# Sample-conditioned mixing, then a GELU MLP with residual, by Strassen products

A Trainium2 kernel in Tile, and a series of changes to it. Each change is traced through the code, then its result is given.

The kernel multiplies each sample of `x` by the `cond_w` matrix that `cond` selects, passes the result through `inter_w` with GELU and through `output_w` with bias, and adds `x` back. Both large products are Winograd-Strassen schemes: the first has two levels, seven outer blocks (`OUTER`), each of seven inner products (`INNER`), and the second has a middle level of seven (`MID`) between them; TensorE accumulates the inner products in the PSUM tags `A`, `B` and `C`. GpSimd forms part of the weight and activation sums, VectorE forms the rest, mostly from copies that ScalarE makes in the PSUM pool `pst`, and intermediate operands go through DRAM tiles. Every step is entered with a time by `at`, and `run` issues the steps sorted by time and then by order of entry, under `tc.manual_schedule()`. Data dependences follow that issue order, and the `bufs` of each pool bound how many tiles of a tag are live together.

## The inputs

The reference program's inputs, by name, type and shape:

~~~text
x: float32 [32, 64, 1024]
itok_B_0_15: int32 [32]
L0_cond_weights: float32 [16, 64, 64]
L0_ffn_inter_w: float32 [1024, 4096]
L0_ffn_inter_b: float32 [4096]
L0_ffn_output_w: float32 [4096, 1024]
L0_ffn_output_b: float32 [1024]
~~~

## The kernel

This version passes the check below.

~~~python
from contextlib import ExitStack
import concourse.bass as bass
import concourse.tile as tile
from concourse import mybir
from concourse.bass import ts
from concourse._compat import with_exitstack
from concourse.masks import make_identity
F32 = mybir.dt.float32
I32 = mybir.dt.int32
AF = mybir.ActivationFunctionType
ALU = mybir.AluOpType
PSUM = bass.MemoryType.PSUM
DRAM = bass.MemoryType.DRAM
LEFT = {1: "11", 2: "12", 3: "s4", 4: "22", 5: "s1", 6: "s2", 7: "s3"}
RIGHT = {1: "11", 2: "21", 3: "22", 4: "t4", 5: "t1", 6: "t2", 7: "t3"}
OUTER = (1, 2, 6, 7, 4, 5, 3)
INNER = (
    (0, 1, "A", True, (0, 0)),
    (1, 2, "B", True, (0, 0)),
    (2, 5, "C", True, (1, 1)),
    (3, 6, "A", False, (0, 1)),
    (5, 3, "C", False, (0, 1)),
    (6, 7, "A", False, (1, 1)),
    (11, 4, "A", False, (1, 0)),
)
SUBS = ((0, 0), (0, 1), (1, 0), (1, 1))
STATE = {
    1: ((("X", None),), None),
    2: ((("D", "X"),), ("D", (0, 0))),
    6: ((("X", "X"),), None),
    7: ((("V", "X"),), None),
    4: ((("D", "V"),), ("D", (1, 0))),
    5: ((("V", "V"), ("X", "X")), ("V", (1, 1))),
    3: ((("X", "X"),), ("X", (0, 1))),
}
MID = (1, 2, 5, 6, 4, 7, 3)
MID_STATE = {
    1: (("X", None),),
    2: (("D", "X"),),
    5: (("Z", None),),
    6: (("X", "X"),),
    4: (("Y", "X"),),
    7: (("X", "Z"), ("Y", "Y")),
    3: (("Z", "Z"),),
}
MID_DONE = {2: (("D", (0, 0)),), 7: (("X", (1, 1)), ("Y", (1, 0))), 3: (("Z", (0, 1)),)}
MID_SUM = 6
MID_END = (1, 2, 5, 6, 7, 4, 3)
MID_STATE_END = {**MID_STATE, 7: (("E", "Z"), ("X", "X")), 4: (("X", "X"),)}
MID_DONE_END = {
    2: (("D", (0, 0)),), 7: (("E", (1, 1)),), 4: (("X", (1, 0)),), 3: (("Z", (0, 1)),),
}
@with_exitstack
def kernel_body(
    ctx: ExitStack,
    tc: tile.TileContext,
    x: bass.AP,
    cond: bass.AP,
    cond_w: bass.AP,
    inter_w: bass.AP,
    inter_b: bass.AP,
    output_w: bass.AP,
    output_b: bass.AP,
    out: bass.AP,
):
    nc = tc.nc
    P = 128
    B, C, T = x.shape
    S, _, D = cond_w.shape
    F = inter_w.shape[1]
    assert 2 * C == P and 2 * D == P
    NR = B // 2
    NH = 2
    HR = NR // NH
    NK = T // P
    KQ = NK // 2
    W = 256
    NG = F // (8 * P)
    MAXP = 1024
    dram = ctx.enter_context(tc.tile_pool(name="dram", bufs=1, space=DRAM))
    YD = {"11": 0, "21": 1, "12": 2, "22": 3, "t1": 2, "t2": 4, "t3": 5, "t4": 6}
    y1_d = [dram.tile([P, KQ, 2 * W], F32, name=f"y1_d{n}") for n in range(7)]
    y1_t1 = dram.tile([P, KQ, 2 * W], F32, name="y1_t1")
    hs_d = {
        (n, A, Bo): dram.tile([P, NH, NG, 2, W], F32, name=f"hs_d{n}{A}{Bo}")
        for n in range(7) for A in range(2) for Bo in range(2)
    }
    w2_d = {
        (n, A): dram.tile([2, P, 2, NG, W], F32, name=f"w2_d{n}{A}")
        for n in range(7) for A in range(2)
    }
    HS = {"11": 0, "12": 1, "22": 2, "s1": 3, "s2": 4, "s3": 5, "s4": 6}
    WT = {"11": 0, "21": 1, "22": 2, "t1": 3, "t2": 4, "t3": 5, "t4": 6}
    x_rows = x.rearrange("(i j) c t -> i (j c) t", j=2)
    out_rows = out.rearrange("(i j) c t -> i (j c) t", j=2)
    w1_v = inter_w.rearrange("(k p) f -> p k f", p=P)
    w2_v = output_w.rearrange("(s A a u p) n -> a A s u p n", A=2, a=2, u=2, p=P)
    table = cond_w.rearrange("s c d -> (s c) d")
    const = ctx.enter_context(tc.tile_pool(name="const", bufs=1))
    NL = 6
    b1 = const.tile([P, F // P], F32, name="b1")
    rows = const.tile([P, NR], I32, name="rows")
    wsel_l = const.tile([P, NL, D], F32, name="wsel_l")
    wpool = ctx.enter_context(tc.tile_pool(name="w", bufs=6))
    cpool = ctx.enter_context(tc.tile_pool(name="c", bufs=14))
    left1 = ctx.enter_context(ExitStack())
    misc = left1.enter_context(tc.tile_pool(name="misc", bufs=2))
    w1i = left1.enter_context(tc.tile_pool(name="w1i", bufs=8))
    yq = ctx.enter_context(tc.tile_pool(name="yq", bufs=7, side="right"))
    right1 = ctx.enter_context(ExitStack())
    yia = right1.enter_context(tc.tile_pool(name="yia", bufs=3, side="right"))
    x0 = right1.enter_context(ExitStack())
    xpool = x0.enter_context(tc.tile_pool(name="x0", bufs=6, side="right"))
    early = x0.enter_context(tc.tile_pool(name="early", bufs=1, side="right"))
    cond_sb = early.tile([P, B], I32, name="cond_sb")
    row_c = early.tile([P, NR], I32, name="row_c")
    wsel_e = early.tile([P, NR - NL, D], F32, name="wsel_e")
    pst = ctx.enter_context(tc.tile_pool(name="pst", bufs=2, space=PSUM))
    acc_pool = ctx.enter_context(tc.tile_pool(name="psacc", bufs=2, space=PSUM))
    late = {"acc": acc_pool}
    steps = []
    def at(time, fn, *args):
        steps.append((time, len(steps), fn, args))
    def run():
        for _, _, fn, args in sorted(steps, key=lambda e: e[:2]):
            fn(*args)
        steps.clear()
    def add(eng, o, a, b, sub=False):
        eng.tensor_tensor(o, a, b, ALU.subtract if sub else ALU.add)
    def cut(t):
        n = t.shape[1]
        step = min(n, max(1, MAXP // t.shape[2]))
        return [slice(i, i + step) for i in range(0, n, step)]
    def pool_add(o, a, b, sub=False):
        for c in cut(o):
            add(nc.gpsimd, o[:, c, :], a[:, c, :], b[:, c, :], sub)
    uid = [0]
    def to_psum(src, tag=None):
        uid[0] += 1
        pool = late["acc"] if tag else pst
        t = pool.tile([P, 2, W], F32, tag=tag or "t", name=f"t{uid[0]}")
        if len(src.shape) == 2:
            t = t.rearrange("p k n -> p (k n)")
        t = t[:, : src.shape[1]]
        nc.scalar.copy(t, src)
        return t
    def right_sums(time, get, gap=0.5):
        e = {}
        v = nc.vector
        def one():
            e.update(get())
            e["p"] = to_psum(e["12"])
        def two():
            add(v, e["t3"], e["22"], e["p"], sub=True)
        def three():
            add(v, e["t1"], e["p"], e["11"], sub=True)
            e["p"] = to_psum(e["11"])
        def four():
            add(v, e["t2"], e["p"], e["t3"])
            e["p"] = to_psum(e["21"])
        def five():
            add(v, e["t4"], e["p"], e["t2"], sub=True)
        for j, f in enumerate((one, two, three, four, five)):
            at(time + j * gap, f)
    def blk(q, a, b):
        return q[:, 2 * a : 2 * a + 2, ts(b, W)]
    def lblk(q, a, b):
        return blk(q, b, a)
    def start_rows():
        nc.sync.dma_start(cond_sb, cond[None, :].to_broadcast([P, B]))
        cond_v = cond_sb.rearrange("p (i j) -> p j i", j=2)
        for j in range(2):
            half = slice(j * C, (j + 1) * C)
            nc.gpsimd.iota(row_c[half, :], [[0, NR]], channel_multiplier=1)
        for j in range(2):
            half = slice(j * C, (j + 1) * C)
            nc.vector.scalar_tensor_tensor(
                rows[half, :], cond_v[half, j, :], float(C), row_c[half, :],
                op0=ALU.mult, op1=ALU.add,
            )
    def wsel(i):
        return wsel_e[:, i, :] if i < NR - NL else wsel_l[:, i - (NR - NL), :]
    def gather(i):
        nc.gpsimd.indirect_dma_start(
            out=wsel(i),
            out_offset=None,
            in_=table,
            in_offset=bass.IndirectOffsetOnAxis(ap=rows[:, i : i + 1], axis=0),
        )
    def first_rows(n):
        _, idx = nc.values_load_multi_w_load_instructions(
            cond[None, : 2 * n], engines=[mybir.EngineType.Activation],
            min_val=0, max_val=S - 1,
            skip_runtime_bounds_check_because="the reference indexes cond_w by it",
        )
        for i in range(n):
            for j in range(2):
                nc.scalar.dma_start(
                    wsel(i)[j * C : (j + 1) * C, :],
                    cond_w[bass.ds(idx[2 * i + j], 1), :, :].rearrange("s c d -> (s c) d"),
                )
    XT = {}
    NF = 2
    FIRST = (0, 1, 2, 3, 6, 7, 4, 5)
    def load_x(i):
        XT[i] = xpool.tile([P, T], F32, tag="x0", name=f"x0_{i}")
        nc.sync.dma_start(XT[i], x_rows[i])
    def warm():
        z = misc.tile([P, 2 * P], F32, tag="m8", name="zeros")
        nc.vector.memset(z, 0.0)
        t = acc_pool.tile([P, 2, W], F32, tag="A", name="warm")
        for _ in range(26):
            nc.tensor.matmul(t[:, 0, :P], z[:, :P], z[:, P:], start=True, stop=True)
    Y = {}
    Y_ORDER = ("11", "21", "t2", "t3", "t4", "12", "22")
    def new_y(a, n):
        Y[a, n] = yq.tile([P, KQ, 2 * W], F32, tag="yq", name=f"y{n}_{a}")
        if n == "12":
            Y[a, "t1"] = Y[a, n]
    YS = {}
    PY = {}
    def mix(i, tag=None):
        pool = acc_pool if tag else pst
        tiles = [
            pool.tile([P, 2, W], F32, tag=tag or "t", name=f"py{i}_{j}") for j in range(2)
        ]
        out = [t.rearrange("p a (k d) -> p (a k) d", d=D) for t in tiles]
        for k in range(NK):
            for j in range(2):
                half = slice(j * C, (j + 1) * C)
                nc.tensor.matmul(
                    out[j][:, k, :],
                    XT[i][half, ts(k, P)],
                    wsel(i)[half, :],
                    start=True,
                    stop=True,
                )
        PY[i] = out
    def mixed(i):
        a, r = divmod(i, HR)
        Bo, c = divmod(r, HR // 2)
        if a == 0:
            dests = [Y[0, f"{ko + 1}{Bo + 1}"][:, :, ts(c, P)] for ko in range(2)]
        else:
            if c % 2 == 0:
                YS[i // 2] = misc.tile([P, NK, 2 * P], F32, tag="m8", name=f"ys{i}")
            dests = [YS[i // 2][:, ts(ko, KQ), ts(c % 2, P)] for ko in range(2)]
        for ko in range(2):
            o = dests[ko].rearrange("p k (j d) -> p k j d", j=2)
            for j in range(2):
                v = PY[i][j][:, ts(ko, KQ), :]
                if ko == 0:
                    nc.scalar.copy(o[:, :, j, :], v)
                else:
                    nc.vector.tensor_copy(o[:, :, j, :], v)
    def load_later(i):
        t = misc.tile([P, 2, T], F32, tag="m8", name=f"xl{i}")
        XT[i] = t[:, 0, :]
        YS[i] = t[:, 1, :].rearrange("p (k n) -> p k n", k=NK)
        nc.sync.dma_start(XT[i], x_rows[i])
    def mixed_later(i):
        for j in range(2):
            o = YS[i][:, :, ts(j, D)]
            if j == 0:
                nc.scalar.copy(o, PY[i][j])
            else:
                nc.vector.tensor_copy(o, PY[i][j])
    def store_later(i):
        Bo, c = divmod(i - HR, HR // 2)
        for ko in range(2):
            nc.sync.dma_start(
                y1_d[YD[f"{ko + 1}{Bo + 1}"]][:, :, ts(c, P)], YS[i][:, ts(ko, KQ), :]
            )
    def store_y1(i):
        r = i - HR
        Bo, c = divmod(r, HR // 2)
        for ko in range(2):
            nc.sync.dma_start(
                y1_d[YD[f"{ko + 1}{Bo + 1}"]][:, :, ts(c // 2, 2 * P)],
                YS[i // 2][:, ts(ko, KQ), :],
            )
    def end_mix():
        x0.close()
        late["yib"] = right1.enter_context(
            tc.tile_pool(name="yib", bufs=3, side="right", reuse_waits="tile")
        )
    def outer_y0(a, b):
        return lambda: {
            n: blk(Y[0, n], a, b)
            for n in ("11", "12", "21", "22", "t1", "t2", "t3", "t4")
        }
    def load_piece(k, e):
        raw = misc.tile([P, 4, 2 * W], F32, tag="m8", name=f"yr{k}")
        for j, n in enumerate(("11", "12", "21", "22")):
            nc.sync.dma_start(raw[:, j, :], y1_d[YD[n]][:, k, :])
            e[n] = raw[:, j, :]
    def piece_targets(k, e):
        t = misc.tile([P, 4, 2 * W], F32, tag="m8", name=f"yt{k}")
        e["t1"] = e["12"]
        for j, n in enumerate(("t2", "t3", "t4")):
            e[n] = t[:, j, :]
        return e
    def store_piece(k, e):
        for n in ("t1", "t2", "t3", "t4"):
            d = y1_t1 if n == "t1" else y1_d[YD[n]]
            nc.sync.dma_start(d[:, k, :], e[n])
    def load_y1(n):
        new_y(1, n)
        d = y1_t1 if n == "12" else y1_d[YD[n]]
        nc.sync.dma_start(Y[1, n], d)
    YI = {}
    def inner_y(a, p):
        q = Y[a, RIGHT[p]]
        pool = yia if p in (1, 2) else late["yib"]
        t = lambda n: pool.tile([P, 2, W], F32, tag=f"yi{p}", name=f"y{n}_{a}_{p}")
        t1 = blk(q, 0, 1)
        if (a, p) == (0, 1):
            t1 = cpool.tile([P, 2, W], F32, tag="c", name="yi1_0_1")
        YI[a, p] = {
            "11": blk(q, 0, 0),
            "21": blk(q, 1, 0),
            "22": blk(q, 1, 1),
            "12": blk(q, 0, 1),
            "t1": t1,
            "t2": t("i2"),
            "t3": t("i3"),
            "t4": t("i4"),
        }
        return YI[a, p]
    W1 = {}
    def load_w1(it, n):
        s = it % NG
        a, b = int(n[0]) - 1, int(n[1]) - 1
        t = wpool.tile([P, KQ, 4 * P], F32, tag="w", name=f"w{n}_{it}")
        nc.sync.dma_start(t, w1_v[:, ts(b, KQ), ts(2 * s + a, 4 * P)])
        W1[it, n] = t
    def outer_w1(it, n):
        l11, l12, l21, l22 = (W1[it, m] for m in ("11", "12", "21", "22"))
        if n in ("s3", "s2"):
            W1[it, n] = wpool.tile([P, KQ, 4 * P], F32, tag="w", name=f"w{n}_{it}")
        if n == "s3":
            pool_add(W1[it, n], l11, l21, sub=True)
        elif n == "s1":
            pool_add(l21, l21, l22)
            W1[it, n] = l21
        elif n == "s2":
            pool_add(W1[it, n], l21, l11, sub=True)
        else:
            pool_add(l12, l12, W1[it, "s2"], sub=True)
            W1[it, n] = l12
    WI = {}
    def inner_w1(it, p):
        q = W1[it, LEFT[p]]
        t = lambda n: w1i.tile([P, 2, W], F32, tag="w1i", name=f"w{n}_{it}_{p}")
        s1 = t("i1") if p in (1, 2, 6) else lblk(q, 1, 0)
        s3, s2, s4 = t("i3"), t("i2"), t("i4")
        if p in (1, 2, 6):
            pool_add(s1, lblk(q, 1, 0), lblk(q, 1, 1))
            pool_add(s2, s1, lblk(q, 0, 0), sub=True)
            pool_add(s4, lblk(q, 0, 1), s2, sub=True)
            pool_add(s3, lblk(q, 0, 0), lblk(q, 1, 0), sub=True)
        else:
            pool_add(s3, lblk(q, 0, 0), lblk(q, 1, 0), sub=True)
            pool_add(s1, lblk(q, 1, 0), lblk(q, 1, 1))
            pool_add(s2, s1, lblk(q, 0, 0), sub=True)
            pool_add(s4, lblk(q, 0, 1), s2, sub=True)
        WI[it, p] = {
            "11": lblk(q, 0, 0),
            "12": lblk(q, 0, 1),
            "22": lblk(q, 1, 1),
            "s1": s1,
            "s2": s2,
            "s3": s3,
            "s4": s4,
        }
    def y_block(a, p, r):
        q = Y[a, RIGHT[p]]
        return {"11": blk(q, 0, 0), "21": blk(q, 1, 0)}.get(r) if r in ("11", "21") else YI[a, p][r]
    def w1_block(it, p, l):
        q = W1[it, LEFT[p]]
        return {"11": lblk(q, 0, 0), "12": lblk(q, 0, 1)}.get(l) if l in ("11", "12") else WI[it, p][l]
    LAST = 7 * NH * NG - 1
    state = {}
    accs = {}
    touched = set()
    def product(blkno, q, nm, mm, operands):
        _, p, bank, start, _ = q
        if start:
            accs[blkno, bank] = late["acc"].tile(
                [P, 2, W], F32, tag=bank, name=f"{nm}{bank}{blkno}"
            )
        mm(accs[blkno, bank], *operands(LEFT[p], RIGHT[p]), start)
    def read(blkno, key, q, nm):
        _, p, bank, _, sub = q
        acc = accs[blkno, bank]
        for tgt, src in STATE[key[1]][0]:
            first = (blkno, tgt, sub) not in touched
            touched.add((blkno, tgt, sub))
            if first and src != tgt:
                t = cpool.tile([P, 2, W], F32, tag="c", name=f"{nm}{tgt}{blkno}_{sub[0]}{sub[1]}")
                if src is None:
                    nc.scalar.copy(t, acc)
                else:
                    add(nc.vector, t, acc, state[src, sub])
                state[tgt, sub] = t
            else:
                t = state[tgt, sub]
                add(nc.vector, t, acc, t)
    def plan_block(base, unit, blkno, key, nm, mm, operands):
        last = {}
        for q in INNER:
            slot = q[0]
            if blkno == LAST and slot == 11:
                slot = 7.5
            if blkno == 0 and slot < 2:
                slot += t0 - 2
            at(base + slot * unit, product, blkno, q, nm, mm, operands)
            at(base + (slot + 1) * unit, read, blkno, key, q, nm)
            last[q[4]] = base + (slot + 1) * unit
        return last
    def mm1(acc, lt, rt, start):
        for u in range(2):
            for k in range(2):
                nc.tensor.matmul(
                    acc[:, u, :],
                    lt[:, k, ts(u, P)],
                    rt[:, k, :],
                    start=start and u == 0 and k == 0,
                    stop=k == 1,
                    skip_group_check=True,
                )
    def mm3(acc, wl, hr, start):
        for k in range(NG):
            nc.tensor.matmul(
                acc, wl[:, k, :], hr[:, k, :], start=start and k == 0, stop=k == NG - 1,
                skip_group_check=True,
            )
    H = {}
    def gelu(it, fin, sub):
        s = it % NG
        t = state[fin[0], sub]
        H[it, fin, sub] = t
        for u in range(2):
            f = 8 * s + 4 * fin[1][0] + 2 * sub[0] + u
            nc.scalar.activation(
                t[:, u, :], t[:, u, :], AF.Gelu_apprx_tanh, bias=b1[:, f : f + 1]
            )
    S1 = {}
    def inner_s1_copy(it, fin, sub):
        S1[it, fin, sub] = to_psum(H[it, fin, sub][:, 1, :], "C")
    def inner_s1(it, fin, sub):
        t = H[it, fin, sub]
        add(nc.vector, t[:, 0, :], S1[it, fin, sub], t[:, 0, :])
    def store_h(it, fin, n):
        a, s = divmod(it, NG)
        A, Bo = fin[1]
        nc.sync.dma_start(hs_d[HS[n], A, Bo][:, a, s, :, :], H[it, fin, n])
    def hidden(base, it, fin):
        v = nc.vector
        subs = {"11": (0, 0), "12": (1, 0), "21": (0, 1), "22": (1, 1)}
        e = {}
        def get(n):
            H[it, fin, n] = e[n] = H[it, fin, subs[n]]
        def new(n):
            H[it, fin, n] = e[n] = cpool.tile(
                [P, 2, W], F32, tag="c", name=f"h{n}_{it}_{fin[1][0]}{fin[1][1]}"
            )
        def do_gelu(n):
            gelu(it, fin, subs[n])
            get(n)
        def a1():
            e["p"] = to_psum(e["21"])
        def a2():
            new("s3")
            add(v, e["s3"], e["11"], e["p"], sub=True)
        def a3():
            add(v, e["21"], e["p"], e["22"])
            H[it, fin, "s1"] = e["s1"] = e["21"]
            e["p"] = to_psum(e["11"])
        def a4():
            new("s2")
            add(v, e["s2"], e["s1"], e["p"], sub=True)
        def a5():
            e["p"] = to_psum(e["12"])
            new("s4")
        def a6():
            add(v, e["s4"], e["p"], e["s2"], sub=True)
        for n, t in (("11", 2.9), ("21", 6.9), ("22", 7.9), ("12", 12.9)):
            at(base + t, do_gelu, n)
            if it >= NG:
                at(base + t + 0.01, inner_s1_copy, it, fin, subs[n])
                at(base + t + 0.45, inner_s1, it, fin, subs[n])
        at(base + 8.3, a1)
        at(base + 9.3, a2)
        at(base + 9.6, a3)
        at(base + 10.6, a4)
        at(base + 13.4, a5)
        at(base + 14.4, a6)
        for n, t in (
            ("11", 4.2), ("22", 9.2), ("s3", 10.5), ("s1", 11), ("s2", 12), ("12", 14.2), ("s4", 15.6),
        ):
            at(base + t, store_h, it, fin, n)
    def load_w2(piece, e):
        s, A, u = piece
        t = misc.tile([P, 2, 2, 2 * W], F32, tag="m8", name=f"w2p_{s}{A}{u}")
        for a in range(2):
            nc.sync.dma_start(
                t[:, a, :, :], w2_v[a, A, s, u].rearrange("p (b n) -> p b n", b=2)
            )
            for b in range(2):
                e[f"{a + 1}{b + 1}"] = t[:, a, b, :]
        e["raw"] = t
    def early_t1(piece, e):
        s, A, u = piece
        if u == 0:
            v = e["raw"].rearrange("p a b (q z m) -> p (a b q) z m", z=2, m=P)
            pool_add(v[:, :, 1, :], v[:, :, 1, :], v[:, :, 0, :], sub=True)
        if A == 0:
            v = e["raw"].rearrange("p a b (z n) -> p (a b) z n", z=2)
            pool_add(v[:, :, 1, :], v[:, :, 1, :], v[:, :, 0, :], sub=True)
    def w2_targets(piece, e):
        s, A, u = piece
        t = misc.tile([P, 4, 2 * W], F32, tag="m8", name=f"w2t_{s}{A}{u}")
        e["t1"] = e["12"]
        for j, n in enumerate(("t2", "t3", "t4")):
            e[n] = t[:, j, :]
        return e
    def store_w2(piece, e, names):
        s, A, u = piece
        for n in names:
            nc.sync.dma_start(
                w2_d[WT[n], A][:, :, u, s, :].rearrange("q p n -> p q n"),
                e[n].rearrange("p (q n) -> p q n", q=2),
            )
    at(-61, warm)
    at(-60, start_rows)
    order = FIRST + (8, 9)
    at(-60, first_rows, NF)
    for j, i in enumerate(order[NF:]):
        at(-50 + 0.1 * j, gather, i)
    for n in Y_ORDER:
        at(-45, new_y, 0, n)
    MIX = 1.06
    NB = 3
    t0 = 2 - (len(order) - NB) * MIX
    M_AT = {i: t0 + (j - NB) * MIX - (2 if j < NB else 0) for j, i in enumerate(order)}
    for j, i in enumerate(order):
        t = M_AT[i]
        at(-40 + 0.1 * j if j < 6 else M_AT[order[j - 6]] + MIX + 0.45, load_x, i)
        at(t, mix, i, "CB"[j % 2])
        at(t + MIX + 0.3, mixed, i)
    at(M_AT[9] + MIX + 1, store_y1, 8)
    at(-39.85, load_w1, 0, "11")
    for j, n in enumerate(("12", "21", "22")):
        at(M_AT[order[3]] + MIX + 0.5 + 0.1 * j, load_w1, 0, n)
    at(-1, lambda: nc.sync.dma_start(b1, inter_b.rearrange("(f p) -> p f", p=P)))
    at(M_AT[9] + MIX + 0.42, end_mix)
    right_sums(M_AT[3] + MIX + 0.5, lambda: inner_y(0, 1))
    ty = M_AT[7] + MIX + 0.8
    for j, (n, b) in enumerate(((0, 1), (1, 1), (0, 0))):
        right_sums(ty + 2.3 * j, outer_y0(n, b))
    right_sums(ty + 6.9, lambda: inner_y(0, 2))
    right_sums(ty + 9.2, outer_y0(1, 0))
    for j, p in enumerate((6, 7, 4, 5, 3)):
        right_sums(7 * (j + 2) - (3.6 if p == 6 else 4.5), lambda p=p: inner_y(0, p))
    later = (12.5, 14.3, 21.8, 26.2, 33, 46.6)
    for j, t in enumerate(later):
        i = NR - NL + j
        at(7.5 + 3 * j, gather, i)
        at(max(t - 6, later[j - 2] + 3.3 if j > 1 else 2), load_later, i)
        at(t, mix, i)
        at(t + 1.4, mixed_later, i)
        at(t + 3.2, store_later, i)
    nit = NH * NG
    W_AT = {
        1: -5, "s3": -1.5, "s1": 1.2, 2: 4, "s2": 7, 6: 10, 7: 13, "s4": 18.2,
        4: 21, 5: 24, 3: 27,
    }
    W_LOAD = {"11": 13, "12": 27, "21": 34, "22": 41}
    w2_pieces = [(s, A, u) for s in range(NG) for A in range(2) for u in range(2)]
    for it in range(nit):
        a, s = divmod(it, NG)
        b0 = 49 * it
        if it > 0:
            for n, t in W_LOAD.items():
                at(b0 - 49 + t, load_w1, it, n)
        for n, t in W_AT.items():
            if it == 0:
                t = {1: -10, 2: -3.5, "s3": -3, "s1": -2}.get(n, t)
            if isinstance(n, str):
                at(b0 + t, outer_w1, it, n)
            else:
                at(b0 + t, inner_w1, it, n)
        for o, p in enumerate(OUTER):
            b = b0 + 7 * o
            plan_block(
                b, 1, 7 * it + o, (it, p), "f", mm1,
                lambda l, r, it=it, p=p, a=a: (w1_block(it, p, l), y_block(a, p, r)),
            )
            fin = STATE[p][1]
            if fin is not None:
                hidden(b, it, fin)
            if it == NG:
                at(b - 49 + 13, load_y1, Y_ORDER[o])
                right_sums(b - 49 + 20, lambda p=p: inner_y(1, p), gap=0.8)
        pieces = []
        if it == 1:
            for k in range(KQ):
                e = {}
                t = b0 + 5 + 10.8 * k
                at(t, load_piece, k, e)
                right_sums(t + 5, lambda k=k, e=e: piece_targets(k, e), gap=0.8)
                at(t + 10.5, store_piece, k, e)
        elif it >= 2:
            n = -(-len(w2_pieces) // (nit - 2))
            for j in range(n):
                i = (it - 2) * n + j
                if i < len(w2_pieces):
                    e = {}
                    t = b0 + 9.5 + 14 * j
                    pc = w2_pieces[i]
                    at(t - 6, load_w2, pc, e)
                    at(t - 2.5, early_t1, pc, e)
                    at(t + 0.6, store_w2, pc, e, ("11", "21", "22"))
                    right_sums(t, lambda pc=pc, e=e: w2_targets(pc, e), gap=0.8)
                    at(t + 5, store_w2, pc, e, ("t1", "t2", "t3", "t4"))
    end1 = 49 * nit
    at(end1 + 0.6, left1.close)
    at(end1 + 0.61, right1.close)
    def open2():
        def pool(name, bufs, **kw):
            return ctx.enter_context(
                tc.tile_pool(name=name, bufs=bufs, reuse_waits="tile", **kw)
            )
        late["wi2"] = pool("wi2", 6)
        late["hi2"] = pool("hi2", 5)
        late["c2"] = pool("c2", 16, side="right")
        late["xb"] = pool("xb", 4, side="right")
        k2 = pool("k2", 1, side="right")
        late["b2"] = k2.tile([P, T // P], F32, name="b2")
        late["ident"] = k2.tile([P, P], F32, name="ident")
    at(end1 + 0.62, open2)
    at(end1 + 9, lambda: nc.sync.dma_start(late["b2"], output_b.rearrange("(c p) -> p c", p=P)))
    at(end1 + 20, lambda: make_identity(nc, late["ident"]))
    HT, WM, HI2, WI2 = {}, {}, {}, {}
    BLK = {"11": (0, 0), "12": (0, 1), "21": (1, 0), "22": (1, 1)}
    def load_h(o, n, t):
        Bo, A = BLK[n]
        pool, tag = (wpool, "w") if (n, t) == ("21", 1) else (yq, "yq")
        h = pool.tile([P, NG, 2, W], F32, tag=tag, name=f"h{n}_{o}_{t}")
        nc.sync.dma_start(h, hs_d[HS[LEFT[OUTER[o]]], A, Bo][:, t])
        HT[o, n, t] = h
    def load_w(o, n):
        A, n1 = BLK["12" if n == "t1" else n]
        t = wpool.tile([P, 2, NG, W], F32, tag="w", name=f"v{n}_{o}")
        nc.sync.dma_start(t, w2_d[WT[RIGHT[OUTER[o]]], A][n1])
        WM[o, n] = t
    def flat(t):
        return t.rearrange("p a b n -> p (a b) n")
    def mid_h(o, n, t):
        h = {m: HT.get((o, m, t)) for m in ("11", "12", "21", "22", "s1", "s2")}
        a, b, sub, dst = {
            "s1": ("21", "22", False, "21"),
            "s2": ("s1", "11", True, "11"),
            "s4": ("12", "s2", True, "12"),
        }[n]
        pool_add(flat(h[dst]), flat(h[a]), flat(h[b]), sub)
        HT[o, n, t] = h[dst]
    def mid_s3(time, o, t):
        e = {}
        def one(k):
            if k == 0:
                pool, tag = (wpool, "w") if (o, t) == (6, 1) else (yq, "yq")
                HT[o, "s3", t] = pool.tile([P, NG, 2, W], F32, tag=tag, name=f"hs3_{o}_{t}")
            e[k] = to_psum(HT[o, "s2", t][:, k])
        def two(k):
            add(nc.vector, HT[o, "s3", t][:, k], HT[o, "22", t][:, k], e[k], sub=True)
        for k in range(NG):
            at(time + 0.8 * k, one, k)
            at(time + 0.8 * k + 0.6, two, k)
    def mid_w(o, n):
        w = {m: WM.get((o, m)) for m in ("11", "21", "22", "t1", "t2")}
        if n == "t2":
            dst = wpool.tile([P, 2, NG, W], F32, tag="w", name=f"v{n}_{o}")
            a, b = w["22"], w["t1"]
        else:
            a, b, dst = {
                "t3": (w["t2"], w["11"], w["11"]),
                "t4": (w["21"], w["t2"], w["21"]),
            }[n]
        pool_add(flat(dst), flat(a), flat(b), sub=True)
        WM[o, n] = dst
    def hin(o, q, n):
        m = LEFT[q]
        if n in ("11", "12"):
            return HT[o, m, 0][:, :, BLK[n][1], :]
        if n in ("s1", "22"):
            return HT[o, m, 1][:, :, int(n == "22"), :]
        return HI2[o, q, n]
    def win(o, q, n):
        m = RIGHT[q]
        if n in ("t2", "t3", "t4"):
            return WI2[o, q, n]
        r, c = BLK["12" if n == "t1" else n]
        return WM[o, m][:, r, :, ts(c, P)]
    def inner_w2(o, q):
        for n, a, b in (("t2", "22", "t1"), ("t3", "t2", "11"), ("t4", "21", "t2")):
            WI2[o, q, n] = late["wi2"].tile([P, NG, P], F32, tag="wi2", name=f"w{n}_{o}{q}")
            pool_add(WI2[o, q, n], win(o, q, a), win(o, q, b), sub=True)
    def inner_h2(time, o, q):
        e = {}
        half = lambda n, k: hin(o, q, n)[:, ts(k, 2), :]
        def new(n, k):
            if k == 0:
                HI2[o, q, n] = late["hi2"].tile([P, NG, W], F32, tag="hi2", name=f"h{n}_{o}{q}")
        def copy(n, k):
            e[n, k] = to_psum(half(n, k))
        def sub(n, a, b, k):
            new(n, k)
            add(nc.vector, half(n, k), half(a, k), e[b, k], sub=True)
        for k in range(2):
            t = time + 0.9 * k
            at(t, copy, "11", k)
            at(t + 0.6, sub, "s2", "s1", "11", k)
            at(t + 1.1, copy, "s2", k)
            at(t + 1.9, sub, "s4", "12", "s2", k)
            at(t + 2.2, sub, "s3", "22", "s2", k)
    def mids(o):
        return MID_END if o == 6 else MID
    MS = {}
    OS = {}
    b2c = lambda n2, n1, n0: late["b2"][:, 4 * n2 + 2 * n1 + n0 : 4 * n2 + 2 * n1 + n0 + 1]
    acc3, seen = {}, set()
    def product3(o, i, r):
        _, p, bank, start, _ = r
        q = mids(o)[i]
        if start:
            acc3[o, i, bank] = late["acc"].tile(
                [P, 2, W], F32, tag=bank, name=f"z{bank}{o}{i}"
            )[:, 0, :]
        mm3(acc3[o, i, bank], win(o, q, RIGHT[p]), hin(o, q, LEFT[p]), start)
    def pair(o, n, t):
        if (o, n, t) not in MS:
            pool, tag = (late["c2"], "c2") if OUTER[o] in (1, 7) else (cpool, "c")
            MS[o, n, t] = pool.tile([P, 2, W], F32, tag=tag, name=f"m{n}{o}{t}")
        return MS[o, n, t]
    def read3(o, i, r):
        _, _, bank, _, (t, n0) = r
        q = mids(o)[i]
        acc = acc3[o, i, bank]
        for tgt, src in (MID_STATE_END if o == 6 else MID_STATE)[q]:
            first = (o, i, tgt, t, n0) not in seen
            seen.add((o, i, tgt, t, n0))
            m = pair(o, tgt, t)[:, n0, :]
            if first and src is None:
                nc.scalar.copy(m, acc)
            elif first:
                add(nc.vector, m, acc, MS[o, src, t][:, n0, :])
            else:
                add(nc.vector, m, acc, m)
    def add_copy(time, dst, src):
        e = {}
        def one():
            e["p"] = to_psum(src(), "C")
        def two():
            add(nc.vector, dst(), e["p"], dst())
        at(time, one)
        at(time + 0.6, two)
    def outer_copy(o, src, blk, t):
        p = OUTER[o]
        m = MS[o, src, t]
        if p in (1, 7):
            OS["XV"[p == 7], blk, t] = m
        if p == 1:
            return
        if p in (6, 7, 3):
            OS["p", o, blk, t] = to_psum(OS["X", blk, t] if p == 7 else m, "C")
            return
        ps = late["acc"].tile([P, 2, W], F32, tag="C", name=f"o{o}{blk[0]}{blk[1]}{t}")
        n2 = STATE[p][1][1][1]
        for n0 in range(2):
            nc.scalar.activation(
                ps[:, n0, :], m[:, n0, :], AF.Identity, bias=b2c(n2, blk[1], n0)
            )
        OS["p", o, blk, t] = ps
    def outer3(o, src, blk, t):
        p = OUTER[o]
        if p == 1:
            return
        m, ps = MS[o, src, t], OS["p", o, blk, t]
        x, v = OS["X", blk, t], OS.get(("V", blk, t))
        if p == 7:
            add(nc.vector, m, ps, m)
        elif p == 2:
            add(nc.vector, m, ps, x)
        elif p == 4:
            add(nc.vector, m, ps, v)
        else:
            if p == 5:
                add(nc.vector, v, ps, v)
            add(nc.vector, x, ps, x)
        OS["out", o, blk, t] = {2: m, 4: m, 5: v, 3: x}.get(p)
    def ends_in(o, blk, t):
        OS["out", o, blk, t] = MS[o, "Z", t]
    XB = {}
    ENDS = [(6, mb, t) for mb in ((1, 1), (1, 0), (0, 1)) for t in range(2)]
    def place(o, blk, t):
        sb, n2 = STATE[OUTER[o]][1][1]
        i0 = t * HR + blk[0] * (HR // 2) + sb * 2
        n0 = n2 * 2 * W + blk[1] * W
        return slice(i0, i0 + 2), slice(n0, n0 + W)
    def load_xb(o, blk, t):
        r, c = place(o, blk, t)
        if (o, blk, t) in ENDS:
            k = ENDS.index((o, blk, t))
            if k % 4 == 0:
                XB["end", k] = yq.tile([P, 4, 2, W], F32, tag="yq", name=f"xe{k}")
            x_t = XB["end", k - k % 4][:, k % 4]
        else:
            x_t = late["xb"].tile([P, 2, W], F32, tag="xb", name=f"xb{o}_{blk[0]}{blk[1]}{t}")
        nc.sync.dma_start(x_t, x_rows[r, :, c].rearrange("v p n -> p v n"))
        XB[o, blk, t] = x_t
    def transpose(o, blk, t, n0s=(0, 1)):
        d = OS["out", o, blk, t]
        tp = late["acc"].tile(
            [P, 2, W], F32, tag="B", name=f"tp{o}_{blk[0]}{blk[1]}{t}{n0s[0]}"
        )
        for n0 in n0s:
            for v in range(2):
                nc.tensor.transpose(tp[:, v, ts(n0, P)], d[:, n0, ts(v, P)], late["ident"])
            OS["tp", o, blk, t, n0] = tp
    def add_x(o, blk, t, n0s=(0, 1)):
        c = slice(n0s[0] * P, (n0s[-1] + 1) * P)
        x_t = XB[o, blk, t][:, :, c]
        add(nc.vector, x_t, OS["tp", o, blk, t, n0s[0]][:, :, c], x_t)
    def store_out(o, blk, t, n0s=(0, 1), eng=nc.sync):
        r, c = place(o, blk, t)
        d = slice(n0s[0] * P, (n0s[-1] + 1) * P)
        eng.dma_start(
            out_rows[r, :, c][:, :, d].rearrange("v p n -> p v n"), XB[o, blk, t][:, :, d]
        )
    H_LOAD = {
        ("11", 0): (-18, -36), ("11", 1): (-14, -29), ("12", 0): (-11, -12.5),
        ("12", 1): (-8, -11.5), ("21", 1): (-6, 0.8), ("21", 0): (-4, 0.7),
        ("22", 0): (-1.5, -5.5), ("22", 1): (5.5, -1.2),
    }
    W_LOAD2 = {"11": (-5, -36), "21": (-3.5, -22), "t1": (-2, -15), "22": (-0.5, -8)}
    POOL2 = (
        ("w", 0, -3, 0.7), ("w", 1, 1, 3), ("s1", 0, 3.2, 7.9), ("t2", 0, 5.9, 5.2),
        ("s1", 1, 8.6, 10.6), ("w", 2, 11.3, 13.3), ("s2", 0, 13.5, 15.5),
        ("s2", 1, 16.2, 18.2), ("w", 3, 18.9, 20.9), ("s4", 0, 21.1, 23.1),
        ("t4", 0, 23.8, 25.8), ("w", 4, 26.5, 28.5), ("t3", 0, 28.7, 30.7),
        ("s4", 1, 31.4, 33), ("w", 5, 34.1, 35.3), ("w", 6, 37, 37.5),
    )
    POOL2_END = POOL2[:9] + (
        ("t3", 0, 21.1), ("w", 4, 23.8), ("t4", 0, 26), ("w", 5, 28.7), ("s4", 0, 30.9),
        ("s4", 1, 33.6), ("w", 6, 36.3),
    )
    for o in range(7):
        b = end1 + 49 * o
        pick = lambda later, first=None: b + (first if o == 0 else later)
        for (n, t), tt in H_LOAD.items():
            at(pick(*tt), load_h, o, n, t)
        for n, tt in W_LOAD2.items():
            at(pick(*tt), load_w, o, n)
        for n, k, *tt in POOL2_END if o == 6 else POOL2:
            if n == "w":
                at(pick(*tt), inner_w2, o, mids(o)[k])
            elif n[0] == "t":
                at(pick(*tt), mid_w, o, n)
            else:
                at(pick(*tt), mid_h, o, n, k)
        mid_s3(b + (18.9 if o == 6 else 24), o, 0)
        mid_s3(b + (22.2 if o == 6 else 28), o, 1)
        for i, q in enumerate(mids(o)):
            bq = b + 7 * i
            inner_h2(bq - 2.2 if (o, i) != (0, 0) else bq + 0.7, o, q)
            rs = INNER
            if (o, i) in ((6, 5), (6, 6)):
                at(bq + 7.01, read3, o, i, (6, 7, "A", False, (1, 0)))
                rs = INNER[:-1] + ((7, 4, "B", True, (1, 0)),)
            for r in rs:
                at(bq + r[0], product3, o, i, r)
                at(bq + r[0] + 1, read3, o, i, r)
            if q == MID_SUM:
                parts = ((0, slice(0, 2), 7.1), (1, slice(0, 2), 12.1))
                if o == 6:
                    parts = (parts[0], (1, slice(1, 2), 7.2), (1, slice(0, 1), 12.1))
                for t, c, f in parts:
                    add_copy(
                        bq + f,
                        lambda o=o, t=t, c=c: MS[o, "Z", t][:, c, :],
                        lambda o=o, t=t, c=c: MS[o, "X", t][:, c, :],
                    )
            for j, (src, mb) in enumerate((MID_DONE_END if o == 6 else MID_DONE).get(q, ())):
                for t in range(2):
                    if (o, i) == (6, 6):
                        add_copy(
                            bq + (1.2, 2.3)[t],
                            lambda o=o, t=t: MS[o, "Z", t],
                            lambda mb=mb, t=t: OS["X", mb, t],
                        )
                        at(bq + 4, ends_in, o, mb, t)
                    f = bq + (7.1, 8.1 if (o, i) == (6, 5) else 12.2)[t] + j
                    if (o, i) != (6, 6):
                        at(f, outer_copy, o, src, mb, t)
                        at(f + 0.7, outer3, o, src, mb, t)
                    if STATE[OUTER[o]][1] is None:
                        continue
                    at(b + 33 if (o, mb, t) in ENDS else f - 1.8, load_xb, o, mb, t)
                    if (o, i) == (6, 6):
                        continue
                    at(f + 2.2, transpose, o, mb, t)
                    at(f + 3.2, add_x, o, mb, t)
                    at(f + 4, store_out, o, mb, t)
    e = end1 + 49 * 7
    for t, n0s, time, eng in (
        (0, (0, 1), 0.02, nc.sync), (1, (1,), 1.02, nc.scalar), (1, (0,), 2.02, nc.sync),
    ):
        at(e + time, transpose, 6, (0, 1), t, n0s)
        at(e + time + 0.5, add_x, 6, (0, 1), t, n0s)
        at(e + time + 0.6, store_out, 6, (0, 1), t, n0s, eng)
    with tc.manual_schedule():
        run()
_INS = [
    "x",
    "itok_B_0_15",
    "L0_cond_weights",
    "L0_ffn_inter_w",
    "L0_ffn_inter_b",
    "L0_ffn_output_w",
    "L0_ffn_output_b",
]
_OUTS = [((32, 64, 1024), "float32")]
def kernel(**inputs):
    import numpy as _np
    import concourse.bacc as _bacc
    import concourse.tile as _tile
    from concourse import mybir as _mybir
    from concourse.bass_utils import run_bass_kernel_spmd as _run
    nc = _bacc.Bacc("TRN2", target_bir_lowering=False, num_devices=1)
    arrays, args = {}, []
    for name in _INS:
        a = _np.ascontiguousarray(inputs[name])
        arrays[f"in_{name}_dram"] = a
        args.append(
            nc.dram_tensor(
                f"in_{name}_dram", a.shape, _mybir.dt.from_np(a.dtype), kind="ExternalInput"
            ).ap()
        )
    for i, (shape, dtype) in enumerate(_OUTS):
        dt = _mybir.dt.from_np(_np.dtype(dtype))
        args.append(nc.dram_tensor(f"out_{i}_dram", shape, dt, kind="ExternalOutput").ap())
    with _tile.TileContext(nc) as tc:
        kernel_body(tc, *args)
    r = _run(nc, [arrays], core_ids=[0])
    got = tuple(r.results[0][f"out_{i}_dram"] for i in range(len(_OUTS)))
    return got[0]
~~~

## The check

Each version is built for the chip and then run in the instruction-level simulator with its race detector on. The run must end, and the outputs must be finite and agree with the reference within bounds. A version can fail by a data race (a PSUM bank conflict among them), a semaphore race, a deadlock, NaN or inf, wrong values, a read of memory that it has not written, or a refusal by the build. The simulator fills memory that was never written with NaN and refuses most reads of bytes that still belong to an earlier tile. Tile gives a tile its slot at its first write; tiles of one tag take their slots in the order in which the code first writes them, while other ready work may be reordered; a deadlock over slots is found when the kernel is built.

## Change 1, to the kernel above

This one passes the check and is taken as given; some later changes start from it.

~~~diff
--- before.py
+++ after.py
@@ -209,7 +209,7 @@
         z = misc.tile([P, 2 * P], F32, tag="m8", name="zeros")
         nc.vector.memset(z, 0.0)
         t = acc_pool.tile([P, 2, W], F32, tag="A", name="warm")
-        for _ in range(26):
+        for _ in range(21):
             nc.tensor.matmul(t[:, 0, :P], z[:, :P], z[:, P:], start=True, stop=True)
     Y = {}
     Y_ORDER = ("11", "21", "t2", "t3", "t4", "12", "22")
~~~

## Change 2, to the kernel above

~~~diff
--- before.py
+++ after.py
@@ -202,15 +202,15 @@
     XT = {}
     NF = 2
     FIRST = (0, 1, 2, 3, 6, 7, 4, 5)
-    def load_x(i):
+    def load_x(i, eng=nc.sync):
         XT[i] = xpool.tile([P, T], F32, tag="x0", name=f"x0_{i}")
-        nc.sync.dma_start(XT[i], x_rows[i])
+        eng.dma_start(XT[i], x_rows[i])
     def warm():
-        z = misc.tile([P, 2 * P], F32, tag="m8", name="zeros")
+        z = misc.tile([P, 3 * P], F32, tag="m8", name="zeros")
         nc.vector.memset(z, 0.0)
         t = acc_pool.tile([P, 2, W], F32, tag="A", name="warm")
-        for _ in range(26):
-            nc.tensor.matmul(t[:, 0, :P], z[:, :P], z[:, P:], start=True, stop=True)
+        for _ in range(11):
+            nc.tensor.matmul(t[:, 1, :], z[:, :P], z[:, P:], start=True, stop=True)
     Y = {}
     Y_ORDER = ("11", "21", "t2", "t3", "t4", "12", "22")
     def new_y(a, n):
@@ -328,11 +328,11 @@
         }
         return YI[a, p]
     W1 = {}
-    def load_w1(it, n):
+    def load_w1(it, n, eng=nc.sync):
         s = it % NG
         a, b = int(n[0]) - 1, int(n[1]) - 1
         t = wpool.tile([P, KQ, 4 * P], F32, tag="w", name=f"w{n}_{it}")
-        nc.sync.dma_start(t, w1_v[:, ts(b, KQ), ts(2 * s + a, 4 * P)])
+        eng.dma_start(t, w1_v[:, ts(b, KQ), ts(2 * s + a, 4 * P)])
         W1[it, n] = t
     def outer_w1(it, n):
         l11, l12, l21, l22 = (W1[it, m] for m in ("11", "12", "21", "22"))
@@ -447,7 +447,8 @@
             )
     S1 = {}
     def inner_s1_copy(it, fin, sub):
-        S1[it, fin, sub] = to_psum(H[it, fin, sub][:, 1, :], "C")
+        tag = "B" if sub == (0, 1) else "C"
+        S1[it, fin, sub] = to_psum(H[it, fin, sub][:, 1, :], tag)
     def inner_s1(it, fin, sub):
         t = H[it, fin, sub]
         add(nc.vector, t[:, 0, :], S1[it, fin, sub], t[:, 0, :])
@@ -488,8 +489,9 @@
         for n, t in (("11", 2.9), ("21", 6.9), ("22", 7.9), ("12", 12.9)):
             at(base + t, do_gelu, n)
             if it >= NG:
-                at(base + t + 0.01, inner_s1_copy, it, fin, subs[n])
-                at(base + t + 0.45, inner_s1, it, fin, subs[n])
+                t += 0.12 if n == "12" else 0.01
+                at(base + t, inner_s1_copy, it, fin, subs[n])
+                at(base + t + (0.3 if n == "12" else 0.44), inner_s1, it, fin, subs[n])
         at(base + 8.3, a1)
         at(base + 9.3, a2)
         at(base + 9.6, a3)
@@ -535,8 +537,8 @@
     at(-61, warm)
     at(-60, start_rows)
     order = FIRST + (8, 9)
-    at(-60, first_rows, NF)
-    for j, i in enumerate(order[NF:]):
+    at(-42, first_rows, NF)
+    for j, i in enumerate(order[NF:] + tuple(range(NR - NL, NR))):
         at(-50 + 0.1 * j, gather, i)
     for n in Y_ORDER:
         at(-45, new_y, 0, n)
@@ -546,13 +548,16 @@
     M_AT = {i: t0 + (j - NB) * MIX - (2 if j < NB else 0) for j, i in enumerate(order)}
     for j, i in enumerate(order):
         t = M_AT[i]
-        at(-40 + 0.1 * j if j < 6 else M_AT[order[j - 6]] + MIX + 0.45, load_x, i)
-        at(t, mix, i, "CB"[j % 2])
+        if j < 6:
+            at(-43 if j < NF else -41 + 0.1 * j, load_x, i, nc.scalar if i in (2, 3) else nc.sync)
+        else:
+            at(M_AT[order[j - 6]] + MIX + 0.45, load_x, i)
+        at(t, mix, i, {3: None}.get(j, "CBC"[j % 2 + (j > 3)]))
         at(t + MIX + 0.3, mixed, i)
     at(M_AT[9] + MIX + 1, store_y1, 8)
-    at(-39.85, load_w1, 0, "11")
+    at(-40.75, load_w1, 0, "11", nc.scalar)
     for j, n in enumerate(("12", "21", "22")):
-        at(M_AT[order[3]] + MIX + 0.5 + 0.1 * j, load_w1, 0, n)
+        at(-39.4 + 0.01 * j, load_w1, 0, n)
     at(-1, lambda: nc.sync.dma_start(b1, inter_b.rearrange("(f p) -> p f", p=P)))
     at(M_AT[9] + MIX + 0.42, end_mix)
     right_sums(M_AT[3] + MIX + 0.5, lambda: inner_y(0, 1))
@@ -566,7 +571,6 @@
     later = (12.5, 14.3, 21.8, 26.2, 33, 46.6)
     for j, t in enumerate(later):
         i = NR - NL + j
-        at(7.5 + 3 * j, gather, i)
         at(max(t - 6, later[j - 2] + 3.3 if j > 1 else 2), load_later, i)
         at(t, mix, i)
         at(t + 1.4, mixed_later, i)
@@ -586,7 +590,7 @@
                 at(b0 - 49 + t, load_w1, it, n)
         for n, t in W_AT.items():
             if it == 0:
-                t = {1: -10, 2: -3.5, "s3": -3, "s1": -2}.get(n, t)
+                t = {1: -10, 2: -8, "s3": -6, "s1": -3}.get(n, t)
             if isinstance(n, str):
                 at(b0 + t, outer_w1, it, n)
             else:
@@ -881,7 +885,7 @@
                 rs = INNER[:-1] + ((7, 4, "B", True, (1, 0)),)
             for r in rs:
                 at(bq + r[0], product3, o, i, r)
-                at(bq + r[0] + 1, read3, o, i, r)
+                at(bq + r[0] + (0.3 if (o, i, r[0]) == (0, 0, 2) else 1), read3, o, i, r)
             if q == MID_SUM:
                 parts = ((0, slice(0, 2), 7.1), (1, slice(0, 2), 12.1))
                 if o == 6:
@@ -910,16 +914,18 @@
                     at(b + 33 if (o, mb, t) in ENDS else f - 1.8, load_xb, o, mb, t)
                     if (o, i) == (6, 6):
                         continue
+                    f += 1.2 if OUTER[o] == 5 else 0.3
                     at(f + 2.2, transpose, o, mb, t)
                     at(f + 3.2, add_x, o, mb, t)
                     at(f + 4, store_out, o, mb, t)
     e = end1 + 49 * 7
-    for t, n0s, time, eng in (
-        (0, (0, 1), 0.02, nc.sync), (1, (1,), 1.02, nc.scalar), (1, (0,), 2.02, nc.sync),
+    for t, n0s, time, sums, eng in (
+        (0, (0, 1), -0.01, 0.05, nc.sync), (1, (1,), 1.02, 1.5, nc.scalar),
+        (1, (0,), 2.02, 2.5, nc.sync),
     ):
         at(e + time, transpose, 6, (0, 1), t, n0s)
-        at(e + time + 0.5, add_x, 6, (0, 1), t, n0s)
-        at(e + time + 0.6, store_out, 6, (0, 1), t, n0s, eng)
+        at(e + sums, add_x, 6, (0, 1), t, n0s)
+        at(e + sums + 0.1, store_out, 6, (0, 1), t, n0s, eng)
     with tc.manual_schedule():
         run()
 _INS = [
~~~

The change reshapes the warm-up, moves early loads, gathers and `W1` sums, sends some copies and mixes to other PSUM tags, and retimes late transposes and reads. Two things are to be checked: whether `inner_s1_copy` tiles in tag `B` and the `mix` in `pst` get slots without a cyclic wait, and whether each `load_xb` gets an `xb` slot despite later `store_out` calls.

Sub (0, 1) is "21" in `hidden`: its copy into `B` runs at base + 6.91 and `inner_s1` reads it at base + 7.35. The `B` products start at base + 1, read at base + 2, and at base + 8, so one of two slots suffices. `mix(3)`, j = 3, takes both `pst` slots at -5.42; `mixed(3)` reads them at -4.06, and the first `to_psum` into `pst` comes at -3.86. The mixes now in `B` start at -9.54, -4.36, -2.24 and -0.12. Their `mixed` calls at -8.18, -3.00 and -0.88, and the read of block 0's `B` product at -5.42, each precede the next user. In `C`, block 0's product at 2 waits for `mixed(9)` at 2.30, whose copies wait on no later matmul. The moved `W1` loads and gathers, all before -39, precede their readers, from -10.6 on, and `s3` at -6 still reads `l21` before `s1` overwrites it at -3.

With b the start of an `o` in 1, 4 or 5, the last six `load_xb` come at b + 40.3, 41.3, 45.4, 46.4, 47.3 and 52.4, over four slots. The first two stores come at b + 46.4 and 47.4, or at 47.3 and 48.3 for `OUTER[o] == 5`. There the fifth load ties with the first store, and `len(steps)` puts the store first, since it was entered at i = 5. Every load follows the store it waits on.

Verdict: it passes the check.

Result: the version passed the check.

## Change 3, on top of change 1

~~~diff
--- before.py
+++ after.py
@@ -541,9 +541,8 @@
     for n in Y_ORDER:
         at(-45, new_y, 0, n)
     MIX = 1.06
-    NB = 3
-    t0 = 2 - (len(order) - NB) * MIX
-    M_AT = {i: t0 + (j - NB) * MIX - (2 if j < NB else 0) for j, i in enumerate(order)}
+    t0 = 2 - (len(order) - NF) * MIX
+    M_AT = {i: t0 + (j - NF) * MIX - (2 if j < NF else 0) for j, i in enumerate(order)}
     for j, i in enumerate(order):
         t = M_AT[i]
         at(-40 + 0.1 * j if j < 6 else M_AT[order[j - 6]] + MIX + 0.45, load_x, i)
~~~

The change replaces `NB` with `NF` in the mix timetable, which moves `t0` and the third entry of `M_AT`. Two things are to be checked: whether the first two products of block 0, timed from `t0` in `plan_block`, come after every `mixed` call that writes their `Y` blocks, and whether `load_x` calls reusing `xpool` slots still follow the `mix` reading them.

With `NF` = 2, `t0` is 2 - 8 × 1.06 = -6.48. `plan_block` adds `t0 - 2` to slots 0 and 1 of block 0, so the first product is issued at -8.48 and the second at -7.48. `M_AT[0]` is -10.6 and `M_AT[1]` is -9.54; `mixed` follows 1.36 later, at -9.24 for row 0 and at -8.18 for row 1.

The first product's moving operand is `blk(Y[0, "11"], 0, 0)`, columns 0 to 255 of two `k` planes. `mixed(0)` fills columns 0 to 127 and `mixed(1)` fills columns 128 to 255. At -8.48 only row 0 has been copied, so the matmul is issued 0.30 before the writer of its right half. Dependences follow issue order, so nothing makes it wait, and half of the operand is read unwritten.

The `xpool` reuse is in order: the load that takes row 2's slot is at -6.48 + 1.51 = -4.97, after `mix(2)` at -6.48. The fault is the early read of `Y[0, "11"]`.

Verdict: it reads memory that it has not written, or goes out of bounds.

Result: the version read memory that it had not written, or went out of bounds.

~~~text
RuntimeError: Attempt to read data for sbuf tensor y11_0_214 (id: 13) accessed memory that's partially uninitialized
~~~

## Change 4, on top of change 1

~~~diff
--- before.py
+++ after.py
@@ -549,14 +549,14 @@
         at(-40 + 0.1 * j if j < 6 else M_AT[order[j - 6]] + MIX + 0.45, load_x, i)
         at(t, mix, i, "CB"[j % 2])
         at(t + MIX + 0.3, mixed, i)
-    at(M_AT[9] + MIX + 1, store_y1, 8)
+    at(t0 + 8 * MIX + 1, store_y1, 8)
     at(-39.85, load_w1, 0, "11")
     for j, n in enumerate(("12", "21", "22")):
         at(M_AT[order[3]] + MIX + 0.5 + 0.1 * j, load_w1, 0, n)
     at(-1, lambda: nc.sync.dma_start(b1, inter_b.rearrange("(f p) -> p f", p=P)))
-    at(M_AT[9] + MIX + 0.42, end_mix)
-    right_sums(M_AT[3] + MIX + 0.5, lambda: inner_y(0, 1))
-    ty = M_AT[7] + MIX + 0.8
+    at(t0 + 8 * MIX + 0.42, end_mix)
+    right_sums(t0 + 2 * MIX + 0.5, lambda: inner_y(0, 1))
+    ty = t0 + 4 * MIX + 0.8
     for j, (n, b) in enumerate(((0, 1), (1, 1), (0, 0))):
         right_sums(ty + 2.3 * j, outer_y0(n, b))
     right_sums(ty + 6.9, lambda: inner_y(0, 2))
~~~

The change times `store_y1`, `end_mix` and the early `right_sums` from `t0` instead of from `M_AT` entries. Two things are to be checked: whether `outer_y0(1, 0)` writes its blocks of `Y[0, "t2"]` before `inner_y(0, 6)` sums read them, and whether `end_mix` falls after the last use of `xpool` and `wsel_e` and before the first `yib` tile.

`t0` is -5.42, so `ty` is -5.42 + 4.24 + 0.8 = -0.38. `outer_y0(1, 0)` starts at `ty + 9.2` = 8.82, and its step `four` writes block (1, 0) of `Y[0, "t2"]` at 10.32. `inner_y(0, 6)` starts at 10.4 and reads that block as `e["21"]` in its own `four`, at 11.9. The other blocks of `t2` are written at 1.12, 3.42 and 5.72. The inputs are ready as well: the first outer sum reads rows 2, 3, 6 and 7, whose last `mixed` is at -1.94, and block (0, 0) at 4.22 follows `mixed(5)` at 0.18. `inner_y(0, 2)` ends at 8.52, before the p = 2 product that first uses its sums, at 9. The sums of `outer_y0(1, 0)` and `inner_y(0, 6)` overlap from 10.4 to 10.82 with one live copy each, so the two `pst` slots suffice.

`end_mix` is now at -5.42 + 8.48 + 0.42 = 3.48. The last readers of `xpool` and `wsel_e` are the matmuls of `mix(9)` at 0.94; rows 10 and up use `wsel_l` and `misc`. `inner_y` takes `late["yib"]` only for p outside (1, 2), first at 10.4. `store_y1` at 4.06 follows `mixed(9)` at 2.30.

Verdict: it passes the check.

Result: the version passed the check.

## Change 5, on top of change 2

~~~diff
--- before.py
+++ after.py
@@ -590,7 +590,7 @@
                 at(b0 - 49 + t, load_w1, it, n)
         for n, t in W_AT.items():
             if it == 0:
-                t = {1: -10, 2: -8, "s3": -6, "s1": -3}.get(n, t)
+                t = {1: -7.9, 2: -5.4, "s3": -4, "s1": -1}.get(n, t)
             if isinstance(n, str):
                 at(b0 + t, outer_w1, it, n)
             else:
@@ -639,7 +639,7 @@
         late["wi2"] = pool("wi2", 6)
         late["hi2"] = pool("hi2", 5)
         late["c2"] = pool("c2", 16, side="right")
-        late["xb"] = pool("xb", 4, side="right")
+        late["xb"] = pool("xb", 5, side="right")
         k2 = pool("k2", 1, side="right")
         late["b2"] = k2.tile([P, T // P], F32, name="b2")
         late["ident"] = k2.tile([P, P], F32, name="ident")
~~~

The change delays the first iteration's early `inner_w1` and `outer_w1` steps and gives the `xb` pool a fifth buffer. Two things are to be checked: whether the larger `xb` pool fits in SBUF beside the other second-phase pools, and whether `inner_w1` and `outer_w1` still write their tiles before the products read them, with `s3` read from `W1[0, "21"]` before `s1` overwrites it.

`open2` adds its pools to `const`, `w`, `c` and `yq`, which stay open. `inner_h2` walks `NG` as two halves of 2, so `NG` is 4 and `F` is 4096. Per partition, `const` holds 128 + 64 + 1536 bytes, or 1.6875 KiB; `w` is 6 × 8 = 48 KiB, `c` 14 × 2 = 28 and `yq` 7 × 8 = 56. The new pools add `wi2` 6 × 2 = 12, `hi2` 5 × 4 = 20, `c2` 16 × 2 = 32 and `xb`, now 5 × 2 = 10.

These sum to 207.6875 KiB. The Trainium skill's page "SBUF — State Buffer" gives 224 KiB less 16 KiB of descriptor scratch, 208 KiB. At most 320 bytes remain for `k2`, which holds `b2` of 32 bytes and `ident` of 512, 544 in all. The pool cannot be placed, so the build stops.

The retimed sums keep their order: `s3` at -4 reads `l21` before `s1` overwrites it at -1, and block 0's `s1` from -7.9 is first used at time 2.

Verdict: the build refuses it.

Result: the version was refused by the build.

~~~text
ValueError: Not enough space for pool "k2" with 0.53125 kb per partition, max_allocated=0 in MemoryType.SB. There was 0.15625 kb per partition left
  Pool allocated at kernel.py:636
  line 961, in kernel: kernel_body(tc, *args)
~~~

## Change 6, to the kernel above

~~~diff
--- before.py
+++ after.py
@@ -881,7 +881,7 @@
                 rs = INNER[:-1] + ((7, 4, "B", True, (1, 0)),)
             for r in rs:
                 at(bq + r[0], product3, o, i, r)
-                at(bq + r[0] + 1, read3, o, i, r)
+                at(bq + r[0] + (0.3 if (o, i, r[0]) == (0, 0, 2) else 1), read3, o, i, r)
             if q == MID_SUM:
                 parts = ((0, slice(0, 2), 7.1), (1, slice(0, 2), 12.1))
                 if o == 6:
@@ -910,16 +910,18 @@
                     at(b + 33 if (o, mb, t) in ENDS else f - 1.8, load_xb, o, mb, t)
                     if (o, i) == (6, 6):
                         continue
+                    f += 1.2 if OUTER[o] == 5 else 0.3
                     at(f + 2.2, transpose, o, mb, t)
                     at(f + 3.2, add_x, o, mb, t)
                     at(f + 4, store_out, o, mb, t)
     e = end1 + 49 * 7
-    for t, n0s, time, eng in (
-        (0, (0, 1), 0.02, nc.sync), (1, (1,), 1.02, nc.scalar), (1, (0,), 2.02, nc.sync),
+    for t, n0s, time, sums, eng in (
+        (0, (0, 1), -0.01, 0.05, nc.sync), (1, (1,), 1.02, 1.5, nc.scalar),
+        (1, (0,), 2.02, 2.5, nc.sync),
     ):
         at(e + time, transpose, 6, (0, 1), t, n0s)
-        at(e + time + 0.5, add_x, 6, (0, 1), t, n0s)
-        at(e + time + 0.6, store_out, 6, (0, 1), t, n0s, eng)
+        at(e + sums, add_x, 6, (0, 1), t, n0s)
+        at(e + sums + 0.1, store_out, 6, (0, 1), t, n0s, eng)
     with tc.manual_schedule():
         run()
 _INS = [
~~~

The change issues one `read3` earlier, delays the transpose, `add_x` and `store_out` steps of finished blocks, and retimes the closing transposes and sums. Two things are to be checked: whether every `load_xb` gets one of the four `xb` slots without waiting on a store behind it, and whether the closing transposes follow all reads into their `MS` tiles and find tag `B` slots.

Let b be the start of an `o` in 1, 4 or 5. The last six `load_xb` come at b + 40.3, 41.3, 45.4, 46.4, 47.3 and 52.4, and `xb` has four slots. For o = 1 and 4 the first two stores come at b + 46.4 and 47.4, before loads five and six. For `OUTER[o] == 5` they come at b + 47.3 and 48.3. The fifth load ties with the first store, and `sorted` on `(time, len(steps))` takes the store first, since it was entered at i = 5 and the load at i = 6. No load on the sync queue stands ahead of the store that frees its slot. The moved `read3`, at bq + 2.3, still follows its product at bq + 2.

For o = 6, i = 6, `MS[6, "Z", 0]` is last written at bq + 6, and its transposes now come at bq + 6.99. Half n0 = 1 of t = 1 ends at bq + 7 and half 0 at bq + 8; their transposes stay at bq + 8.02 and 9.02. Tag `B` is written at bq + 6.99, 7, 8.02 and 9.02 and read at bq + 7.05, 8, 8.5 and 9.5, so each slot is read before its next user.

Verdict: it passes the check.

Result: the version passed the check.

## Change 7, on top of change 1

~~~diff
--- before.py
+++ after.py
@@ -541,15 +541,14 @@
     for n in Y_ORDER:
         at(-45, new_y, 0, n)
     MIX = 1.06
-    NB = 3
-    t0 = 2 - (len(order) - NB) * MIX
-    M_AT = {i: t0 + (j - NB) * MIX - (2 if j < NB else 0) for j, i in enumerate(order)}
+    t0 = 2 - (len(order) - NF) * MIX
+    M_AT = {i: t0 + (j - NF) * MIX - (2 if j < NF else 0) for j, i in enumerate(order)}
     for j, i in enumerate(order):
         t = M_AT[i]
         at(-40 + 0.1 * j if j < 6 else M_AT[order[j - 6]] + MIX + 0.45, load_x, i)
         at(t, mix, i, "CB"[j % 2])
         at(t + MIX + 0.3, mixed, i)
-    at(M_AT[9] + MIX + 1, store_y1, 8)
+    at(t0 + 8 * MIX + 1, store_y1, 8)
     at(-39.85, load_w1, 0, "11")
     for j, n in enumerate(("12", "21", "22")):
         at(M_AT[order[3]] + MIX + 0.5 + 0.1 * j, load_w1, 0, n)
@@ -563,7 +562,7 @@
     right_sums(ty + 9.2, outer_y0(1, 0))
     for j, p in enumerate((6, 7, 4, 5, 3)):
         right_sums(7 * (j + 2) - (3.6 if p == 6 else 4.5), lambda p=p: inner_y(0, p))
-    later = (12.5, 14.3, 21.8, 26.2, 33, 46.6)
+    later = (11.6, 13.9, 21.8, 26.2, 33, 46.6)
     for j, t in enumerate(later):
         i = NR - NL + j
         at(7.5 + 3 * j, gather, i)
~~~

The change computes `t0` and `M_AT` from `NF`, retimes `store_y1` from `t0`, and moves the first two `later` mixes earlier. Two things are to be checked: whether the `pst` and `m8` slots used by the earlier mixes come free without a cyclic wait, and whether block 0's first products follow the `mixed` calls that write their `Y` blocks.

`mix(10)` moves to 11.6 and `mixed_later(10)` to 13.0. `inner_y(0, 6)` runs its sums at 10.4, 10.9, 11.4, 11.9 and 12.4. `three` at 11.4 frees the "12" copy and makes the "11" copy. `mix(10)` takes the free `pst` slot, and the other once `four`'s add at 11.9 has read the "11" copy. Both slots are now its own. `four` then calls `to_psum(e["21"])`, which needs a third.

The slots are freed by `mixed_later(10)`: one by `nc.scalar.copy`, one by `nc.vector.tensor_copy`. By the Trainium skill's page "PSUM — Partial Sum Buffer", both queues are strict FIFO. On ScalarE the waiting copy, at 11.9, stands ahead; on VectorE `five` at 12.4, which reads that copy, stands ahead. The circle is closed. `m8` is not in it: `xl10` and `xl11` follow `zeros` and `ys8`, stored at 3.0.

Block 0 is faulty too: with `t0` = -6.48 its first product, at -8.48, precedes `mixed(1)` at -8.18. That read needs a run, and slots are settled when the kernel is built, so the deadlock is met first.

Verdict: it deadlocks.

Result: the version deadlocked.

~~~text
DeadlockException: Deadlock detected!
Tile t21_684 (needed by I-685, InstTensorCopy from kernel.py::145) is waiting for a slot of tag 't' of pool 'pst' (bufs=2); all of that tag's slots are held by py10_0_665, py10_1_666.
If the tiles on a line above must be live at the same time, raise bufs= for their tag or give some of them another tag.
  line 953, in kernel: with _tile.TileContext(nc) as tc:
~~~

## Change 8, on top of change 1

~~~diff
--- before.py
+++ after.py
@@ -563,7 +563,7 @@
     right_sums(ty + 9.2, outer_y0(1, 0))
     for j, p in enumerate((6, 7, 4, 5, 3)):
         right_sums(7 * (j + 2) - (3.6 if p == 6 else 4.5), lambda p=p: inner_y(0, p))
-    later = (12.5, 14.3, 21.8, 26.2, 33, 46.6)
+    later = (11.6, 13.9, 21.8, 26.2, 33, 46.6)
     for j, t in enumerate(later):
         i = NR - NL + j
         at(7.5 + 3 * j, gather, i)
~~~

The change moves the first two entries of `later` earlier, and with them their `load_later`, `mix`, `mixed_later` and `store_later` steps. Two things are to be checked: whether the two `pst` tiles of each moved `mix` and the nearby `to_psum` tiles obtain slots without a cyclic wait, and whether each `gather` and `m8` slot is ready for the moved steps.

`later[0]` = 11.6 puts `mix(10)` at 11.6 and `mixed_later(10)` at 13.0. `right_sums` for p = 6 starts at 10.4 with steps 0.5 apart. At 11.4 `three` reads the "12" copy, which frees its `pst` slot, and makes the "11" copy. `mix(10)` takes the freed slot for its first tile, and the second slot once `four` at 11.9 has read the "11" copy in its add. `four` then issues `to_psum(e["21"])` on ScalarE, and both of the two slots belong to `mix(10)`.

One slot is freed by `nc.scalar.copy(o, PY[i][j])` and the other by `nc.vector.tensor_copy(o, PY[i][j])`, both at 13.0. ScalarE and VectorE take work strictly in order. ScalarE's copy waits behind the "21" copy, and VectorE's waits behind `five` at 12.4, which reads the "21" copy. So the "21" copy waits for a slot, and both releases wait for the "21" copy: a circle.

The second place holds. `gather` 10 and 11 are at 7.5 and 10.5, before their mixes at 11.6 and 13.9. The `m8` loads at 5.6 and 7.9 follow the `warm` reads and `store_y1` at 3.0.

Verdict: it deadlocks.

Result: the version deadlocked.

~~~text
DeadlockException: Deadlock detected!
Tile t21_684 (needed by I-685, InstTensorCopy from kernel.py::145) is waiting for a slot of tag 't' of pool 'pst' (bufs=2); all of that tag's slots are held by py10_0_665, py10_1_666.
If the tiles on a line above must be live at the same time, raise bufs= for their tag or give some of them another tag.
  line 954, in kernel: with _tile.TileContext(nc) as tc:
~~~
